# A change to a kernel

A Trainium2 kernel in raw Bass. Each change is traced through the code before it is run; then its result is given, and at the end why.

## The inputs

From the reference program:

~~~python
kernel_name = 'mk_sandwich_d2_jaxref_r8_7b5e5b'
~~~

The reference program's inputs, by name, type and shape:

~~~text
L0_attn_x: float32 [8, 256, 128]
L0_attn_w_qkv: float32 [384, 128]
L0_attn_w_out: float32 [128, 128]
L0_attn_b_out: float32 [128]
L0_attn_norm_g: float32 [1, 16, 1, 1]
L0_attn_norm_b: float32 [1, 16, 1, 1]
L0_ffn_Wqkv: float32 [6, 128, 3072]
L0_ffn_q_scale: float32 [6, 64]
L0_ffn_k_scale: float32 [6, 64]
L0_ffn_Wo: float32 [6, 1024, 128]
L0_ffn_ln_g: float32 [6, 128]
L0_ffn_ln_b: float32 [6, 128]
L0_ffn_W1: float32 [6, 128, 682]
L0_ffn_b1: float32 [6, 682]
L0_ffn_W2: float32 [6, 341, 128]
L0_ffn_b2: float32 [6, 128]
L1_attn_Wq: float32 [128, 128]
L1_attn_Wk: float32 [128, 128]
L1_attn_Wv: float32 [128, 128]
L1_attn_Wo: float32 [128, 128]
L1_attn_rel_emb: float32 [32, 16]
L1_ffn_gate_w: float32 [128, 8]
L1_ffn_gate_b: float32 [8]
L1_ffn_w1: float32 [8, 128, 512]
L1_ffn_b1: float32 [8, 512]
L1_ffn_w2: float32 [8, 512, 128]
L1_ffn_b2: float32 [8, 128]
~~~

## The kernel

This version passes the check below. Parts that the changes do not touch are left out, as marked.

~~~python
from contextlib import ExitStack
import concourse.bass as bass
from concourse import mybir
from concourse.alu_op_type import AluOpType as ALU
ACT = mybir.ActivationFunctionType
F32 = mybir.dt.float32
BF16 = mybir.dt.bfloat16
AX = mybir.AxisListType.X
P = 128
B, S, DIM, H = 8, 256, 128, 16
TOK = B * S
DEPTH = 6
ITEMS = DEPTH * B
DH = 64
PAIRS = H // 2
WIN = 32
NW = S // WIN
FF = int(DIM * 4 * 2 / 3)
# ... lines 19 to 34 left out
LN_S4 = LN_S3 + 3 * B
# ... lines 36 to 42 left out
JOBS = [job for y in range(4)
        for job in ((0, range(y, H, 4)), (1, range(y, H // 2, 4)), (1, range(H // 2 + y, H, 4)))]
NJ = len(JOBS)
LAG = 4
GATE_OPS, TAIL_OPS = 13, 6
def wait(eng, s, value):
    if not isinstance(value, int) or value > 0:
        eng.wait_ge(s, value)
def build(nc, a, out):
    ctx = ExitStack()
    with ctx:
        def sb(name, shape, dt=F32):
            return ctx.enter_context(nc.sbuf_tensor(name, shape, dt))
        def sem(name):
            return ctx.enter_context(nc.semaphore(name))
        bank = [ctx.enter_context(nc.psum_tensor(f"bank{i}", [P, 512], F32)) for i in range(3)]
        quad = ctx.enter_context(nc.psum_tensor("quad", [P, 4, 512], F32))
        sbank, obank = quad[:, 0:2, :], quad[:, 2:4, :]
        bank += [sbank[:, 0, :], sbank[:, 1, :]]
        lnbank = ctx.enter_context(nc.psum_tensor("lnbank", [P, 512], F32))
# ... lines 63 to 67 left out
        ident, onesm, blk = const("ident"), const("onesm"), const("blk")
        ident_bf = cbf[:, 0:P]
        maskv = cbf[:, P:].rearrange("p (r n) -> p r n", r=2)
        X = sb("X", [P, B, S])
        Z = sb("Z", [P, B, S])
        qk = sb("qk", [P, 16, 512])
# ... lines 74 to 97 left out
        qn = work[:, 1]
        t1 = work[:, 2]
        t2 = work[:, 3]
        rot = qk[:, 0:8, :]
        qT = sb("qT", [P, PAIRS, S])
        kT = sb("kT", [P, PAIRS, KW])
        vp = sb("vp", [P, NW, PAIRS, VB])
        mx = sb("mx", [P, 2, PAIRS])
        rd = sb("rd", [P, 2, PAIRS])
        aoT = sb("aoT", [P, PAIRS, S])
        ge = sb("ge", [P, 3, S])
        hT = sb("hT", [P, 3, S])
        vflat = vp[:, :, :, :].rearrange("p w q n -> p (w q n)")
        qTf = qT[:, :, :].rearrange("p a t -> p (a t)")
        aoTf = aoT[:, :, :].rearrange("p a t -> p (a t)")
        kTf = kT[:, :, :].rearrange("p a t -> p (a t)")
# ... lines 114 to 120 left out
        bias = sb("bias", [P, H, S])
        sh = sb("sh", [P, 2, 512])
        px = sb("px", [P, 2, 512])
        pT = sb("pT", [P, 2, 512])
        ao = sb("ao", [P, 2, 512])
# ... lines 126 to 140 left out
        mw2 = [f[:, 0:NE * EF // 2].rearrange("p (e c n) -> p e c n", e=NE // 2, c=4) for f in (kTf, tabf)]
        relv = sb("relv", [WIN, H])
        uh = sb("uh", [H, 384])
        relu_dram = nc.dram_tensor("rel_by_distance", [H, 384], F32)
        s3w = wqk[:, 0:5 * P]
# ... lines 146 to 157 stand in the diff
        mb1 = sb("mb1", [P, NE, 4])
        mb2 = sb("mb2", [P, NE, DIM])
        s4xn = (t1[:, 0, :], lnt[:, :])
        s4x = ao[:, 0, :]
        s4xt = (t1[:, 1, :], aoTf[:, 0:512])
# ... lines 163 to 166 left out
        cmp1, cmp2, cmp3 = (ge[:, i, :].rearrange("p (i n) -> p i n", i=4) for i in range(3))
# ... lines 168 to 179 left out
        ld_tables = sem("ld_tables")
        ld_const, ld_x, ld_s1, ld_vec = sem("ld_const"), sem("ld_x"), sem("ld_s1"), sem("ld_vec")
        ld_qk = [[sem(f"ld_{n}{half}") for half in range(2)] for n in "qk"]
        ld_v = sem("ld_v")
        ld_o, ld_w1, ld_w2 = sem("ld_o"), sem("ld_w1"), sem("ld_w2")
        ld_s3, ld_s4, ld_gate = sem("ld_s3"), sem("ld_s4"), sem("ld_gate")
        rel_in = sem("rel_in")
        stored = sem("stored")
        vp_cleared = sem("vp_cleared")
        cleared, tab_done, masks_cast = sem("cleared"), sem("tab_done"), sem("masks_cast")
        ln_mean, ln_d, ln_sq, ln_var, ln_eps, ln_rstd, ln_wide, ln_done = (
            sem("ln_" + n) for n in ("mean", "d", "sq", "var", "eps", "rstd", "wide", "done"))
        s1 = {n: sem("s1_" + n) for n in ("wt", "wts", "xt", "x", "qkv", "sb", "kv", "sb2", "g", "bd", "u", "pr", "n2",
                                          "n2m", "nr", "rn", "qg", "o", "os", "y", "ys", "x1")}
        z_ready = sem("z_ready")
        xs_ready = sem("xs_ready")
        p_full, v_full, t_full = sem("p_full"), sem("v_full"), sem("t_full")
        v_even = [sem("v_even0"), sem("v_even1")]
        v_done, t_done = sem("v_done"), sem("t_done")
        sq_done, n2_raw, n2_done, rn_done = sem("sq_done"), sem("n2_raw"), sem("n2_done"), sem("rn_done")
        parts_done, sum_done, rot_done = sem("parts_done"), sem("sum_done"), sem("rot_done")
        sc_full, po_full, hd_full, ct_full = sem("sc_full"), sem("po_full"), sem("hd_full"), sem("ct_full")
        mx_done, sh_done, px_done = sem("mx_done"), sem("sh_done"), sem("px_done")
        seeded = sem("seeded")
        pt_full, pt_done = sem("pt_full"), sem("pt_done")
        ot_full, ot_done = sem("ot_full"), sem("ot_done")
# ... lines 206 to 213 stand in the diff
        s1bank = bank + [obank[:, 0, :], obank[:, 1, :], lnbank]
        def group(stream, j):
            return stream[:, 2 * j:2 * j + 2, :].rearrange("p b t -> p (b t)")
        block = ctx.enter_context(nc.Block())
        @block.sync
        def _(sp):
# ... lines 220 to 233 left out
            def load_qk(l, kind, half):
                lo = kind * H * DH + half * 512
                sp.dma_start(wqk[:, lo:lo + 512], a["L0_ffn_Wqkv"][l, :, lo:lo + 512]).then_inc(ld_qk[kind][half], 16)
# ... lines 237 to 255 left out
            for half, t in ((0, b1a), (1, b1g)):
                for c in range(3):
                    n = P if c < 2 else FFR
                    lo = half * FF + c * P
                    sp.dma_start(t[0:n, c, :], a["L0_ffn_b1"][:, lo:lo + n].rearrange("l p -> p l"), allow_slow_non_contiguous=True).then_inc(ld_vec, 16)
            sp.wait_ge(s3["ub"], 1)
# ... lines 262 to 268 left out
            def load_xs(t, b, odd):
                if t < B:
                    sp.wait_ge(ln_done, unit1(b // 2, 2) + 1)
                else:
                    wait(sp, z_ready, t + 1)
# ... lines 274 to 276 left out
            def spread_values(t, j, slot):
                w = 2 * j + 2 * slot
                for o in range(2):
                    rows = slice(64 * o + WIN * slot, 64 * o + WIN * slot + WIN)
# ... lines 281 to 342 left out
        def _(pe):
            def ln_mean_pe(src, w, u, b=lnbank):
                wait(pe, ln_done, u)
                nc.tensor.matmul(b[:, 0:w], onesm, src, start=True, stop=True).then_inc(ln_mean, 1)
            def ln_var_pe(w, u, b=lnbank):
                pe.wait_ge(ln_sq, u + 1)
                for i in range(w // P):
                    mm = nc.tensor.matmul(b[:, 2 * i:2 * i + 2], lnsq[:, i * P:i * P + P], onesm[:, 0:2], start=True, stop=True)
                mm.then_inc(ln_var, 1)
# ... lines 352 to 448 left out
            def projection(t, s, odd):
                r, half, kind = s // 4, (s // 2) % 2, s % 2
# ... lines 451 to 457 left out
                lo = kind * H * DH + half * 512
# ... lines 459 to 478 left out
            def scores(i, k):
# ... lines 480 to 482 left out
                for q in range(4):
                    for w in range(4):
                        lo = r * P + w * WIN
# ... lines 486 to 493 left out
            def turn_probs(i, k):
                pe.wait_ge(px_done, 4 * i + k + 1)
                wait(pe, ao_done, 4 * i + k)
# ... lines 497 to 499 left out
            def weigh(i, k):
# ... lines 501 to 504 left out
                wait(pe, ao_done, 4 * i + k)
                wait(pe, ot_done, 4 * i + k)
# ... lines 507 to 528 left out
            def hidden(i, c):
                if c == 0:
                    pe.wait_ge(ffn_in, i + 1)
                    pe.wait_ge(ld_w1, (i // B) * 16 + 16)
                else:
                    pe.wait_ge(h_done, 3 * i + c)
                n = P if c < 2 else FFR
                for half in range(2):
                    mm = nc.tensor.matmul(bank[2][0:n, half * S:half * S + S], w1[:, half * FF + c * P:half * FF + c * P + n],
                                          lnt[:, S:2 * S], start=True, stop=True)
                mm.then_inc(hd_full, 1)
            def contract(i):
                pe.wait_ge(h_done, 3 * i + 3)
                pe.wait_ge(ld_w2, (i // B) * 32 + 32)
                for c in range(3):
                    mm = nc.tensor.matmul(bank[2][:, 0:S], w2[:, c, :], hT[:, c, :], start=(c == 0), stop=(c == 2))
                mm.then_inc(ct_full, 1)
            def step(t, odd, p0, p1, p2, p3=True):
                i, f = t - 1, t - 2
                for s in range(8):
                    if p0:
                        projection(t, s, odd)
                    if s >= LAG and p0:
                        turn(t, s - LAG, s)
                    if s < LAG and p1:
# ... lines 554 to 561 stand in the diff
                        scores(t, 0)
                    if s in (2, 4, 6) and p1:
                        turn_out(i, s // 2 - 1)
                    if s == 0 and p2:
                        turn_out(f, 3)
                    if s % 2 == 0 and p1:
                        turn_probs(i, s // 2)
                    if s % 2 == 1 and p1:
                        weigh(i, s // 2)
                    if s in (3, 5, 7) and p0:
                        values(t, s // 2 - 1, odd)
                    if s == 1 and p1:
                        values(i, 3, 1 - odd)
                    if s == 0 and p2:
                        project_out(f)
                    if s == 1 and p2:
                        pe.wait_ge(xf_ready, f + 1)
# ... lines 579 to 584 stand in the diff
                        contract(f)
            pe.wait_ge(masks_cast, 1)
            pe.wait_ge(ln_done, LN_S2)
            nc.tensor.matmul(bank[3][:, :], ident_bf, maskv[:, 0, :], start=True, stop=True)
            nc.tensor.matmul(bank[4][:, :], ident_bf, maskv[:, 0, :], start=True, stop=True).then_inc(seeded, 1)
# ... lines 590 to 598 left out
            def project3(b, k, u):
                wait(pe, s3["part"], 2 * b + k)
                if k == 0:
                    pe.wait_ge(ln_done, u + 2)
                if k < 2:
                    for n in range(2):
                        mm = nc.tensor.matmul(lnbank[:, n * S:n * S + S], s3w[:, (2 * k + n) * P:(2 * k + n) * P + P], s3xn,
                                              start=True, stop=True)
                else:
                    for n in range(2):
                        mm = nc.tensor.matmul(lnbank[:, n * P:n * P + P], s3xn[:, n * P:n * P + P], s3w[:, 4 * P:5 * P],
                                              start=True, stop=True)
                mm.then_inc(s3["proj"], 1)
# ... lines 612 to 618 stand in the diff
                    pe.wait_ge(z_ready, b + (ITEMS + 1))
                    wait(pe, s3["v"], b)
                    ln_mean_pe(Z[:, b, :], S, u)
                if slot in (1, 4):
                    ln_var_pe(S, u + slot // 4)
                if slot in (2, 5):
                    ln_wide_pe(S, u + slot // 5)
                if slot == 3:
                    pe.wait_ge(x2_ready, b + 1)
# ... lines 628 to 705 stand in the diff
            def norm_input(g, slot):
                if g < B // 2:
                    if slot == 1:
                        ln_mean_pe(group(X, g), 512, g + LN_S4)
                    if slot == 2:
                        ln_var_pe(512, g + LN_S4)
                    if slot == 3:
                        ln_wide_pe(512, g + LN_S4)
            def up(g, e, c):
                n = 4 * e + c
                wait(pe, s4["relu"], 4 * NE * g + n - 1)
                nc.tensor.matmul(bank[2 + n % 2][:, :], mw1[:, e, c * P:c * P + P], s4xn[g % 2], start=True,
                                 stop=True).then_inc(s4["hf"], 1)
            def down(g, e):
                pe.wait_ge(s4["relu"], 4 * NE * g + 4 * e + 4)
                wait(pe, s4["ofr"], NE * g + e - 1)
# ... lines 722 to 729 left out
            for g in range(B // 2):
                pe.wait_ge(ln_done, g + (LN_S4 + 1))
# ... lines 732 to 747 left out
        def _(act):
# ... lines 749 to 753 left out
            nc.scalar.copy(w1t, bank[1][:, :]).then_inc(s1["wts"], 1)
# ... lines 755 to 758 left out
            def visit1(j, k):
                one, two = s1bank[2 * j], s1bank[2 * j + 1]
                if k == 0:
                    act.wait_ge(s1["xt"], j + 1)
                    nc.scalar.copy(group(X, j), one[:, :]).then_inc(s1["x"], 1)
# ... lines 764 to 775 left out
                if k == 10:
                    act.wait_ge(s1["o"], j + 1)
                    for bb in range(2):
                        last = nc.scalar.activation(s1a[j][:, bb * 256:bb * 256 + 256], one[:, bb * 256:bb * 256 + 256],
# ... lines 780 to 795 left out
            def take_turned(i, c, s):
                r, half, kind = c // 4, (c // 2) % 2, c % 2
# ... lines 798 to 801 left out
                if kind == 0:
                    last = nc.scalar.copy(qT[:, pairs, r * P:r * P + P], src)
                else:
                    lo = WIN + r * P
                    last = nc.scalar.copy(kT[:, pairs, lo:lo + P], src)
# ... lines 807 to 815 left out
            def take_out(i, k):
                r, g = k // 2, k % 2
                act.wait_ge(ot_full, 4 * i + k + 1)
                if k == 0:
                    wait(act, po_full, i)
                nc.scalar.copy(aoT[:, 4 * g:4 * g + 4, r * P:r * P + P],
                               obank[:, 1, :].rearrange("p (a n) -> p a n", a=4)).then_inc(ot_done, 1)
            def gelu(i, c):
                n = P if c < 2 else FFR
                act.wait_ge(hd_full, 3 * i + c + 1)
                nc.scalar.activation(ge[0:n, c, :], bank[2][0:n, S:2 * S], ACT.Gelu,
                                     bias=b1g[0:n, c, bass.ds(i // B, 1)]).then_inc(ge_done, 1)
            def step(t, odd, p0, p1, p2, p3=True):
                i, f = t - 1, t - 2
                for s in range(8):
# ... lines 831 to 844 left out
                    if s == 1 and p2:
                        act.wait_ge(z1_done, f + 1)
                        nc.scalar.copy(xf[0:64, :], Z[0:64, f % B, :])
                        nc.scalar.copy(xf[64:P, 1:S], Z[64:P, f % B, 0:S - 1]).then_inc(xf_ready, 1)
# ... lines 849 to 871 left out
            def prepare(b, odd, slot, u):
                if slot in (0, 3):
                    ln_sq_act(S, u + slot // 3)
                if slot == 8:
                    act.wait_ge(s3["proj"], 3 * b + 3)
                    wait(act, s3["pv"], NJ * b - NJ)
# ... lines 878 to 917 stand in the diff
            step3(0, 0, True, False)
            for b in range(1, B - 2, 2):
# ... lines 920 to 926 stand in the diff
                if g < B // 2:
                    wait(act, s4["xt"], g)
                    nc.scalar.copy(s4x, group(X, g)).then_inc(s4["xc"], 1)
            def squares_out(g):
# ... lines 931 to 933 left out
            ln_sq_act(512, LN_S4)
            token_sources(0)
            for g in range(B // 2):
# ... lines 937 to 939 left out
                nc.scalar.copy(s4xt[g % 2], bank[1][:, :]).then_inc(s4["xts"], 1)
                act.wait_ge(s4["d"], GATE_OPS * g + 3)
                nc.scalar.activation(pe_[:, :, :], lh[:, :, :], ACT.Exp).then_inc(s4["ex"], 1)
                for n in range(4 * NE):
                    act.wait_ge(s4["hf"], 4 * NE * g + n + 1)
                    nc.scalar.activation(h1[:, (n // 4) % 2, n % 4, :], bank[2 + n % 2][:, :], ACT.Relu,
                                         bias=mb1[:, n // 4, n % 4:n % 4 + 1]).then_inc(s4["relu"], 1)
# ... lines 947 to 952 left out
        def _(dve):
            tt, red = nc.vector.tensor_tensor, nc.vector.tensor_reduce
            def ln_d_dve(src, w, u, b=lnbank):
                dve.wait_ge(ln_mean, u + 1)
                tt(lnd[:, 0:w], src, b[:, 0:w], ALU.subtract).then_inc(ln_d, 1)
            def ln_eps_dve(w, u, b=lnbank):
                dve.wait_ge(ln_var, u + 1)
                nc.vector.tensor_scalar(lnv[:, 0:w // P], b[:, 0:2 * (w // P)].rearrange("p (i o) -> p i o", o=2)[:, :, 0],
                                        1e-5, None, ALU.add).then_inc(ln_eps, 1)
            def ln_out_dve(dst, w, u, b=lnbank):
                dve.wait_ge(ln_wide, u + 1)
                tt(dst, lnd[:, 0:w], b[:, 0:w], ALU.mult).then_inc(ln_done, 1)
# ... lines 965 to 975 left out
            tt(uh[:, :], bank[2][0:H, 0:384], const("neg")[0:H, :], ALU.add).then_inc(s3["ub"], 1)
# ... lines 977 to 979 left out
            def eps1(j, n, b):
                dve.wait_ge(ln_var, unit1(j, n) + 1)
                nc.vector.tensor_scalar(s1lnv[:, j, :], b[:, 0:8].rearrange("p (i o) -> p i o", o=2)[:, :, 0],
                                        1e-5, None, ALU.add).then_inc(ln_eps, 1)
# ... lines 984 to 1027 left out
            def tables(k):
                scale = scales[:, k, :, :]
                tt(tab[:, :, 2 * k, :, :], rotc[:, 2 * k].unsqueeze(1).broadcast_to([P, DEPTH, 2, DH]),
                   scale.unsqueeze(2).broadcast_to([P, DEPTH, 2, DH]), ALU.mult)
                for lo, other in ((0, DH // 2), (DH // 2, 0)):
                    last = tt(tab[:, :, 2 * k + 1, :, lo:lo + DH // 2],
# ... lines 1034 to 1051 left out
            def heads(ap):
# ... lines 1053 to 1063 left out
            def norms(t, m):
                lo = square_of(2 * m)
                wait(dve, rn_done, 4 * t + m - 1)
                red(n2[:, m % 2, :], qk[:, lo:lo + 2, :].rearrange("p a (h d) -> p (a h) d", d=DH), AX, ALU.add).then_inc(n2_raw, 1)
            def by_pair(ap):
                return ap.rearrange("p (q o n) -> p o q n", o=2, n=DH)
            def shift_scores(i, k):
# ... lines 1071 to 1073 left out
                red(m, sc, AX, ALU.max).then_inc(mx_done, 1)
                dve.wait_ge(mx_done, 4 * i + k + 1)
                wait(dve, px_done, 4 * i + k - 1)
                tt(by_pair(sh[:, k % 2, :]), sc, m.unsqueeze(3).broadcast_to([P, 2, 4, DH]), ALU.subtract).then_inc(sh_done, 1)
# ... lines 1078 to 1083 left out
            def divide_out(i, k):
# ... lines 1085 to 1088 left out
                nc.vector.reciprocal(r, o[:, :, :, DH]).then_inc(rd_done, 1)
                dve.wait_ge(rd_done, 4 * i + k + 1)
                wait(dve, ot_full, 4 * i + k - 1)
                tt(by_pair(ao[:, b, :]), o[:, :, :, 0:DH], r.unsqueeze(3).broadcast_to([P, 2, 4, DH]),
                   ALU.mult).then_inc(ao_done, 1)
            def add_attention(i):
                dve.wait_ge(po_full, i + 1)
                z = Z[:, i % B, :]
                tt(z, z, bank[2][:, 0:S], ALU.add).then_inc(z1_done, 1)
            def scale_norm(i):
                l = bass.ds(i // B, 1)
                ln_out_dve(lnt[:, 0:S], S, LN_S2 + i, bank[2])
                dve.wait_ge(ln_done, i + (LN_S2 + 1))
                nc.vector.tensor_scalar(lnt[:, S:2 * S], lnt[:, 0:S], lng[:, l], lnb[:, l], ALU.mult, ALU.add).then_inc(ffn_in, 1)
            def gate(i, c):
# ... lines 1104 to 1106 left out
                nc.vector.scalar_tensor_tensor(out=hT[0:n, c, :], in0=bank[2][0:n, 0:S], scalar=b1a[0:n, c, l],
                                               in1=ge[0:n, c, :], op0=ALU.add, op1=ALU.mult).then_inc(h_done, 1)
            def add_feed_forward(i):
                dve.wait_ge(ct_full, i + 1)
                z = Z[:, i % B, :]
                nc.vector.scalar_tensor_tensor(out=z, in0=bank[2][:, 0:S], scalar=b2c[:, bass.ds(i // B, 1)], in1=z, op0=ALU.add,
                                               op1=ALU.add).then_inc(z_ready, 1)
            def step(t, odd, p0, p1, p2, p3=True):
                i, f = t - 1, t - 2
                for s in range(8):
                    if s == 0 and p3:
                        add_feed_forward(t - 3)
                    if s == 1 and p2:
                        add_attention(f)
                    if s == 3 and p2:
                        ln_eps_dve(S, LN_S2 + f, bank[2])
                    if s == 2 and p2:
                        ln_d_dve(xf[:, :], S, LN_S2 + f, bank[2])
                    if s == 7 and p2:
# ... lines 1126 to 1137 stand in the diff
                        seed(t, 0)
                    if s % 2 == 1 and p0:
                        norms(t, s // 2)
                    if s == 5 and p2:
                        gate(f, 0)
                    if s % 2 == 1 and p1:
# ... lines 1144 to 1154 left out
            def prepare(b, odd, slot, u):
# ... lines 1156 to 1160 left out
                if slot == 2:
                    ln_out_dve(lnt[:, 0:S], S, u)
                    dve.wait_ge(ln_done, u + 1)
                    tt(x, x, lnt[:, 0:S], ALU.add).then_inc(x2_ready, 1)
# ... lines 1165 to 1167 left out
                if slot == 5:
                    wait(dve, s3["v"], b)
                    ln_out_dve(s3xn, S, u + 1)
                if slot in (6, 7):
                    n = slot - 6
                    dve.wait_ge(s3["proj"], 3 * b + n + 1)
                    tt(s3part[:, n, :], lnbank[:, :], const("rope")[:, 512 * n:512 * n + 512], ALU.mult).then_inc(s3["part"], 1)
                    dve.wait_ge(s3["part"], 2 * b + n + 1)
                    if n == 0:
                        wait(dve, s3["qm"], b)
# ... lines 1178 to 1220 stand in the diff
            step3(0, 0, True, False)
            for b in range(1, B - 2, 2):
# ... lines 1223 to 1229 stand in the diff
            def norm_input(g, slot):
                if g < B // 2:
                    if slot == 0:
                        ln_d_dve(group(X, g), 512, g + LN_S4)
                    if slot == 1:
                        ln_eps_dve(512, g + LN_S4)
                    if slot == 2:
                        ln_out_dve(s4xn[g % 2], 512, g + LN_S4)
# ... lines 1238 to 1291 left out
            for g in range(B // 2):
# ... lines 1293 to 1300 left out
                for e in range(NE):
# ... lines 1302 to 1306 left out
                    wait(dve, s4["acc"], (NE - 1) * g + (max(e - 2, 1) if e >= 2 else 0))
# ... lines 1308 to 1314 left out
        def _(pool):
# ... lines 1316 to 1318 left out
            def rotate(t, m):
                pair = rot[:, 2 * m:2 * m + 2, :]
                lo = swapped_of(2 * m)
# ... lines 1322 to 1325 left out
                tt(direct, direct, swapped, ALU.add).then_inc(sum_done, 1)
# ... lines 1327 to 1333 left out
                tt(whole, whole, rn[:, m % 2, :].unsqueeze(2).broadcast_to([P, H, DH]), ALU.mult).then_inc(rot_done, 1)
# ... lines 1335 to 1358 left out
            nc.gpsimd.memset(qTf[:, 0:4 * H * WIN], 0.0)
            pool.wait_ge(ld_s3, 16 * 7)
            for k in (0, 2):
                src = s3w[:, k * P:k * P + P].rearrange("p (h o d) -> p h o d", o=2, d=HD // 2)
                dst = s3w[:, k * P + P:k * P + 2 * P].rearrange("p (h o d) -> p h o d", o=2, d=HD // 2)
                nc.gpsimd.tensor_scalar(dst[:, :, 0, :], src[:, :, 1, :], -1.0, None, ALU.mult)
                last = nc.gpsimd.tensor_copy(dst[:, :, 1, :], src[:, :, 0, :])
# ... lines 1366 to 1372 stand in the diff
                              const("headm").unsqueeze(2).broadcast_to([P, 4, P]), ALU.mult)
                last.then_inc(s3["qm"], 1)
            def step3(b, next_batch, batch_before):
                u = 3 * b + (LN_S3 + 1)
                if next_batch:
                    for n in range(2):
                        inverse_deviations(S, (u if batch_before else LN_S3 + 2) + n)
                    mask_q(b + 1, (b + 1) % 2)
                if batch_before:
# ... lines 1382 to 1394 left out
            for g in range(B // 2):
# ... lines 1396 to 1398 left out
                tt(acc[:, :], oms[:, 0, :], oms[:, 1, :], ALU.add).then_inc(s4["acc"], 1)
                if g + 1 < B // 2:
                    inverse_deviations(512, g + 1 + LN_S4)
                for e in range(2, NE):
                    pool.wait_ge(s4["om"], NE * g + e + 1)
                    pool.wait_ge(s4["acc"], (NE - 1) * g + e - 1)
                    tt(acc[:, :], acc[:, :], oms[:, e % 2, :], ALU.add).then_inc(s4["acc"], 1)
            root(B // 2 - 1)
def constants():
# ... lines 1408 to 1416 left out
    half = np.arange(0, DH, 2, dtype=f)
# ... lines 1418 to 1423 left out
    scale = base[None, :] ** power[:, None]
    scale = np.concatenate([scale, scale], -1).astype(f)
# ... lines 1426 to 1450 left out
    hidden = np.where((key > q) | (key < q - WIN), -1e30, 0.0)
# ... lines 1452 to 1455 left out
    first[0:WIN] = np.tile(own_first(np.where(key < 0, -1e30, hidden)), (1, PAIRS))
# ... lines 1457 to 1477 left out
~~~

## The check

Each version is built for the chip and then run in the instruction-level simulator with its race detector on. The run must end, and the outputs must be finite and agree with the reference within bounds. A version can fail by a data race, a semaphore race, a deadlock, NaN or inf, wrong values, a read of memory that it has not written, or a refusal by the build. The simulator fills memory that was never written with NaN and refuses most reads of bytes that still belong to an earlier tile.

## Change 1, to the kernel above

~~~diff
--- before.py
+++ after.py
@@ -146,12 +146,15 @@
         s3wo = wv[:, 0:4 * P].rearrange("p (g n) -> p g n", g=4)
         s3xn = t1[:, 0, 0:S]
         s3part = qn
-        dn, rdn = (sb(n, [P, 2, 4]) for n in ("dn", "rdn"))
+        dn, rdn = (sb(n, [P, 2, 2, 2, 4]) for n in ("dn", "rdn"))
         s3q, s3k = t1[:, 1, 0:S], (t1[:, 1, S:2 * S], t1[:, 0, S:2 * S])
         qm = rotf[:, 0:8 * S].rearrange("p (o y t) -> p o y t", o=2, y=4)
         vs = qTf[:, 0:4 * H * WIN].rearrange("p (o i h n) -> p o i h n", o=2, i=2, h=H)
         s3ot = aoTf[:, 0:4 * S].rearrange("p (y t) -> p y t", y=4)
         s3y = aoTf[:, 4 * S:5 * S]
+        s3px = (px[:, 0, :], px[:, 1, :], ao[:, 0, :])
+        s3raw = [t.rearrange("p c t -> p (c t)")[:, 0:2 * S] for t in (ge[:, :, :], hT[:, :, :])]
+        turned = (bank[2][:, :].rearrange("p (q n) -> p q n", q=4), quad[:, :, 3 * P:4 * P])
         mw1 = vflat[:, 0:NE * EF].rearrange("p (e f) -> p e f", e=NE)
         gw = sb("gw", [P, NE])
         gb = sb("gb", [P, NE])
@@ -206,8 +209,8 @@
         o_full, rd_done, ao_done = sem("o_full"), sem("rd_done"), sem("ao_done")
         z1_done, xf_ready, ffn_in = sem("z1_done"), sem("xf_ready"), sem("ffn_in")
         ge_done, h_done = sem("ge_done"), sem("h_done")
-        s3 = {n: sem("s3_" + n) for n in ("w", "proj", "part", "qk", "qm", "v", "full", "add", "mx", "px", "pn", "rdn",
-                                          "ptf", "pts", "pv", "ot", "y", "ys", "u", "ub")}
+        s3 = {n: sem("s3_" + n) for n in ("w", "proj", "part", "qk", "qm", "v", "full", "mx", "px", "rdn", "raw",
+                                          "rdw", "ptf", "pts", "pv", "ot", "y", "ys", "u", "ub")}
         x2_ready, x3_ready = sem("x2_ready"), sem("x3_ready")
         s4 = {n: sem("s4_" + n) for n in ("gate", "xc", "xt", "xts", "d", "ex", "hf", "relu", "of", "ofr", "om", "acc",
                                           "ysq", "t", "rs", "out")}
@@ -554,8 +557,8 @@
                         turn(i, s + 8 - LAG, s, not p0)
                     if s == 4 and p2:
                         ln_wide_pe(S, LN_S2 + f, bank[2])
-                    if s in (5, 6) and p2:
-                        hidden(f, s - 5)
+                    if s == 6 and p2:
+                        hidden(f, 1)
                     if s in (0, 2, 4) and p1:
                         scores(i, s // 2 + 1)
                     if s == 6 and p0:
@@ -579,6 +582,8 @@
                         ln_mean_pe(xf[:, :], S, LN_S2 + f, bank[2])
                     if s == 2 and p2:
                         ln_var_pe(S, LN_S2 + f, bank[2])
+                    if s == 5 and p2:
+                        hidden(f, 0)
                     if s == 6 and p2:
                         hidden(f, 2)
                     if s == 7 and p2:
@@ -612,7 +617,7 @@
             def out3(b):
                 pe.wait_ge(s3["ot"], 2 * b + 2)
                 for g in range(4):
-                    mm = nc.tensor.matmul(lnbank[:, 0:S], s3wo[:, g, :], s3ot[:, g, :], start=(g == 0), stop=(g == 3))
+                    mm = nc.tensor.matmul(lnbank[:, S:2 * S], s3wo[:, g, :], s3ot[:, g, :], start=(g == 0), stop=(g == 3))
                 mm.then_inc(s3["y"], 1)
             def prepare(b, slot, u):
                 if slot == 0:
@@ -628,78 +633,98 @@
                     ln_mean_pe(X[:, b, :], S, u + 1)
                 if slot in (6, 7, 8):
                     project3(b, slot - 6, u)
-            def finish(b, slot, u, after_v):
-                if slot == 9:
-                    pe.wait_ge(s3["v"], b + 3 if after_v else B)
+            def finish(b, slot, u):
+                if slot == 8:
+                    wait(pe, s3["part"], min(2 * b + 4, 2 * B))
                     pe.wait_ge(ln_done, u)
                     out3(b)
+                if slot == 9:
+                    pe.wait_ge(s3["ys"], b + 1)
+                    wait(pe, s3["v"], min(b + 2, B))
+                    ln_mean_pe(s3y, S, u)
                 if slot == 10:
-                    pe.wait_ge(s3["ys"], b + 1)
-                    ln_mean_pe(s3y, S, u)
+                    ln_var_pe(S, u)
                 if slot == 11:
-                    ln_var_pe(S, u)
-                if slot == 12:
                     ln_wide_pe(S, u)
-            def scores3(b, odd, y):
-                if y == 0:
+            def scores3(b, odd, y, r):
+                if y == 0 and r == 0:
                     pe.wait_ge(s3["qk"], 2 * b + 2)
                     pe.wait_ge(s3["qm"], b + 1)
-                wait(pe, s3["add"], NJ * b + 3 * y)
-                for r in range(2):
-                    w = P * (r + 1)
-                    for g in range(4):
-                        rows = slice(WIN * g, WIN * g + WIN)
-                        mm = nc.tensor.matmul(quad[:, g, P * r:P * r + w], qm[rows, odd, y, r * P:r * P + P],
-                                              s3k[odd][rows, 0:w], start=True, stop=True)
+                wait(pe, s3["mx"], NJ * b + 3 * y - (0 if r else 2))
+                w = P * (r + 1)
+                for g in range(4):
+                    rows = slice(WIN * g, WIN * g + WIN)
+                    mm = nc.tensor.matmul(quad[:, g, P * r:P * r + w], qm[rows, odd, y, r * P:r * P + P],
+                                          s3k[odd][rows, 0:w], start=True, stop=True)
                 mm.then_inc(s3["full"], 1)
-            def attend(b, odd, m):
-                if 2 <= m <= NJ + 1:
-                    n = m - 2
-                    pe.wait_ge(s3["pn"], NJ * b + n + 1)
-                    wait(pe, s3["pts"], NJ * b + n)
-                    for q in range(4):
-                        mm = nc.tensor.transpose(bank[2][:, q * P:q * P + P], px[:, n % 2, q * P:q * P + P], ident)
-                    mm.then_inc(s3["ptf"], 1)
-                if m >= 3:
-                    n = m - 3
-                    r, heads = JOBS[n]
-                    y = n // 3
-                    pe.wait_ge(s3["pts"], NJ * b + n + 1)
-                    if n == 0:
-                        pe.wait_ge(s3["v"], b + 1)
-                    if n in (0, 6):
-                        wait(pe, s3["ot"], 2 * b - 1 + n // 6)
-                    lo = (y % 2) * S + r * P
-                    for kb in range(r + 1):
-                        for x, h in enumerate(heads):
-                            row, q = WIN * (h // 4), x * (r + 1) + kb
-                            mm = nc.tensor.matmul(bank[y // 2][row:row + WIN, lo:lo + P], vs[:, odd, kb, h, :],
-                                                  pT[:, n % 2, q * P:q * P + P], start=(kb == 0), stop=(kb == r))
-                    mm.then_inc(s3["pv"], 1)
+            def turn3(n):
+                pe.wait_ge(s3["px"], n + 1)
+                wait(pe, s3["pts"], n - 1)
+                for q in range(4):
+                    mm = nc.tensor.transpose(turned[n % 2][:, q, :], s3px[n % 3][:, q * P:q * P + P], ident)
+                mm.then_inc(s3["ptf"], 1)
+            def weigh3(n):
+                b, m = n // NJ, n % NJ
+                r, heads = JOBS[m]
+                y = m // 3
+                pe.wait_ge(s3["pts"], n + 1)
+                if m == 0:
+                    pe.wait_ge(s3["v"], b + 1)
+                if m in (0, 6):
+                    wait(pe, s3["ot"], 2 * b - 1 + m // 6)
+                lo = (y % 2) * S + r * P
+                for kb in range(r + 1):
+                    for x, h in enumerate(heads):
+                        row, q = WIN * (h // 4), x * (r + 1) + kb
+                        mm = nc.tensor.matmul(bank[y // 2][row:row + WIN, lo:lo + P], vs[:, b % 2, kb, h, :],
+                                              pT[:, n % 2, q * P:q * P + P], start=(kb == 0), stop=(kb == r))
+                mm.then_inc(s3["pv"], 1)
+            def spread_inverses(b, half):
+                pe.wait_ge(s3["rdn"], 2 * b + half + 1)
+                pe.wait_ge(s3["raw"], 2 * b + half + 1)
+                for y in range(2):
+                    for r in range(2):
+                        lo = y * S + r * P
+                        for g in range(4):
+                            mm = nc.tensor.matmul(bank[half][WIN * g:WIN * g + WIN, lo:lo + P],
+                                                  rdn[:, half, y, r, g:g + 1].broadcast_to([P, WIN]), ident, start=True, stop=True)
+                mm.then_inc(s3["rdw"], 1)
             def step3(b, odd, next_batch, batch_before):
                 u = 3 * b + (LN_S3 + 1)
-                for m in range(NJ + 3):
-                    attend(b, odd, m)
+                for m in range(NJ if next_batch else NJ + 4):
+                    n = NJ * b + m
+                    if 2 <= n <= NJ * B + 1:
+                        turn3(n - 2)
+                    if m in (0, 3, 6, 9):
+                        scores3(b, odd, m // 3, 1)
+                    if m in (1, 4, 7):
+                        scores3(b, odd, m // 3 + 1, 0)
+                    if m == 10 and next_batch:
+                        scores3(b + 1, 1 - odd, 0, 0)
+                    if 3 <= n <= NJ * B + 2:
+                        weigh3(n - 3)
                     if next_batch:
                         prepare(b + 1, m, u if batch_before else LN_S3 + 2)
                     if batch_before:
-                        finish(b - 1, m, u + 2 if next_batch else u, next_batch)
-                    if m in (2, 5, 8):
-                        scores3(b, odd, m // 3 + 1)
-                    if m == NJ + 2 and next_batch:
-                        scores3(b + 1, 1 - odd, 0)
+                        finish(b - 1, m, u + 2 if next_batch else u)
+                    if m == 3 and batch_before:
+                        spread_inverses(b - 1, 1)
+                    if m == 9:
+                        spread_inverses(b, 0)
+                    if m == 15:
+                        spread_inverses(b, 1)
             pe.wait_ge(ld_s3, 16 * 7)
             pe.wait_ge(s3["w"], 1)
             for slot in range(9):
                 prepare(0, slot, LN_S3)
-            scores3(0, 0, 0)
+            scores3(0, 0, 0, 0)
             step3(0, 0, True, False)
             for b in range(1, B - 2, 2):
                 step3(b, 1, True, True)
                 step3(b + 1, 0, True, True)
             step3(B - 1, 1, False, True)
-            for slot in range(9, 13):
-                finish(B - 1, slot, LN_S4 - 1, False)
+            for slot in range(8, 12):
+                finish(B - 1, slot, LN_S4 - 1)
             pe.wait_ge(ld_gate, 64)
             pe.wait_ge(ld_s4, 16 * (NE + 1))
             pe.wait_ge(x3_ready, B)
@@ -878,40 +903,50 @@
                     nc.scalar.copy(vs[:, odd, :, :, 0:HD], lnbank[:, 0:2 * P].rearrange("p (i h d) -> p i h d", i=2, h=H))\
                         .then_inc(s3["v"], 1)
             def finish(b, slot, u):
+                if slot == 8:
+                    act.wait_ge(s3["y"], b + 1)
+                    nc.scalar.copy(s3y, lnbank[:, S:2 * S]).then_inc(s3["ys"], 1)
                 if slot == 9:
-                    act.wait_ge(s3["y"], b + 1)
-                    nc.scalar.copy(s3y, lnbank[:, 0:S]).then_inc(s3["ys"], 1)
-                if slot == 10:
                     ln_sq_act(S, u)
-            def attend(b, m):
-                if 2 <= m <= NJ + 1:
-                    act.wait_ge(s3["ptf"], NJ * b + m - 1)
-                    wait(act, s3["pv"], NJ * b + m - 3)
-                    nc.scalar.copy(pT[:, m % 2, :], bank[2][:, :]).then_inc(s3["pts"], 1)
-                if m < NJ:
-                    r, heads = JOBS[m]
-                    w = P * (r + 1)
-                    act.wait_ge(s3["mx"], NJ * b + m + 1)
-                    wait(act, s3["ptf"], NJ * b + m - 1)
-                    for n in range(len(heads)):
-                        last = nc.scalar.activation(px[:, m % 2, n * w:n * w + w], sh[:, m % 2, n * w:n * w + w], ACT.Exp,
-                                                    bias=mx[:, m % 2, n:n + 1], accum_out=dn[:, m % 2, n:n + 1])
-                    last.then_inc(s3["px"], 1)
-            def take_out3(b, odd, n):
-                act.wait_ge(s3["pv"], NJ * b + 6 * n + 6)
-                wait(act, s3["y"], b)
-                nc.scalar.copy(aoTf[:, 512 * n:512 * n + 512].rearrange("p (c t) -> p c t", c=4),
-                               bank[n][:, :].rearrange("p (c t) -> p c t", c=4)[:, :, ::-1]).then_inc(s3["ot"], 1)
+            def take_turned3(n):
+                act.wait_ge(s3["ptf"], n + 1)
+                wait(act, s3["pv"], n - 1)
+                nc.scalar.copy(pT[:, n % 2, :].rearrange("p (q n) -> p q n", q=4), turned[n % 2]).then_inc(s3["pts"], 1)
+            def exps3(b, m):
+                n = NJ * b + m
+                r, heads = JOBS[m]
+                w = P * (r + 1)
+                act.wait_ge(s3["mx"], n + 1)
+                wait(act, s3["ptf"], n - 2)
+                if m in (0, 6):
+                    wait(act, s3["rdn"], 2 * b - 1 + m // 6)
+                for x, h in enumerate(heads):
+                    g = h // 4
+                    last = nc.scalar.activation(s3px[n % 3][:, x * w:x * w + w], sh[:, n % 2, x * w:x * w + w], ACT.Exp,
+                                                bias=mx[:, n % 2, x:x + 1], scale=-1.0,
+                                                accum_out=dn[:, m // 6, (m // 3) % 2, r, g:g + 1])
+                last.then_inc(s3["px"], 1)
+            def take_raw(b, half):
+                act.wait_ge(s3["pv"], NJ * b + 6 * half + 6)
+                wait(act, s3["ot"], 2 * b - 1 + half)
+                nc.scalar.copy(s3raw[half].rearrange("p (c t) -> p c t", c=4),
+                               bank[half][:, :].rearrange("p (c t) -> p c t", c=4)[:, :, ::-1]).then_inc(s3["raw"], 1)
             def step3(b, odd, next_batch, batch_before):
                 u = 3 * b + (LN_S3 + 1)
-                for m in range(NJ + 3):
-                    attend(b, m)
+                for m in range(NJ if next_batch else NJ + 3):
+                    n = NJ * b + m
                     if next_batch:
                         prepare(b + 1, 1 - odd, m, u if batch_before else LN_S3 + 2)
                     if batch_before:
                         finish(b - 1, m, u + 2 if next_batch else u)
-                    if m in (10, 14):
-                        take_out3(b, odd, m // 14)
+                    if m < NJ:
+                        exps3(b, m)
+                    if 2 <= n <= NJ * B + 1:
+                        take_turned3(n - 2)
+                    if m == 2 and batch_before:
+                        take_raw(b - 1, 1)
+                    if m in (8, 14):
+                        take_raw(b, m // 14)
             act.wait_ge(s3["w"], 1)
             for slot in range(9):
                 prepare(0, 0, slot, LN_S3)
@@ -920,7 +955,7 @@
                 step3(b, 1, True, True)
                 step3(b + 1, 0, True, True)
             step3(B - 1, 1, False, True)
-            for slot in range(9, 13):
+            for slot in range(8, 12):
                 finish(B - 1, slot, LN_S4 - 1)
             act.wait_ge(ld_gate, 64)
             def token_sources(g):
@@ -1126,12 +1161,13 @@
                         gate(f, 2)
                     if p0:
                         parts(t, s)
-                    if s == 4 and p2:
-                        scale_norm(f)
                     if s == 6 and p2:
                         gate(f, 1)
                     if s in (0, 2, 4) and p1:
                         shift_scores(i, s // 2 + 1)
+                    if s == 4 and p2:
+                        scale_norm(f)
+                    if s in (0, 2, 4) and p1:
                         seed(i, s // 2 + 1)
                     if s == 6 and p0:
                         shift_scores(t, 0)
@@ -1178,43 +1214,53 @@
                     tt((s3q, s3k[odd])[n], s3part[:, n, 0:S], s3part[:, n, S:2 * S], ALU.add).then_inc(s3["qk"], 1)
             def finish(b, slot, u):
                 x = X[:, b, :]
+                if slot == 9:
+                    ln_d_dve(s3y, S, u)
                 if slot == 10:
-                    ln_d_dve(s3y, S, u)
+                    ln_eps_dve(S, u)
                 if slot == 11:
-                    ln_eps_dve(S, u)
-                if slot == 12:
                     ln_out_dve(lnt[:, 0:S], S, u)
                     dve.wait_ge(ln_done, u + 1)
                     tt(x, x, lnt[:, 0:S], ALU.add).then_inc(x3_ready, 1)
-            def attend(b, m):
-                r, hs = JOBS[m]
+            def shift3(b, m):
+                n = NJ * b + m
+                r, heads = JOBS[m]
                 w = P * (r + 1)
-                dve.wait_ge(s3["full"], 4 * b + m // 3 + 1)
-                wait(dve, s3["px"], NJ * b + m - 1)
-                part = sh[:, m % 2, :].rearrange("p (h n) -> p h n", n=w)
-                groups = (slice(0, 4), slice(0, 2), slice(2, 4))[m % 3]
-                tt(part, quad[:, groups, P * r:P * r + w], bias[:, hs[0]:hs[-1] + 1:4, S - w:S], ALU.add).then_inc(s3["add"], 1)
-                dve.wait_ge(s3["add"], NJ * b + m + 1)
-                red(mx[:, m % 2, 0:len(hs)], part, AX, ALU.max, negate=True).then_inc(s3["mx"], 1)
-            def normalise3(b, m):
-                r, hs = JOBS[m]
-                n = len(hs)
-                dve.wait_ge(s3["px"], NJ * b + m + 1)
-                nc.vector.reciprocal(rdn[:, m % 2, 0:n], dn[:, m % 2, 0:n]).then_inc(s3["rdn"], 1)
-                dve.wait_ge(s3["rdn"], NJ * b + m + 1)
-                part = px[:, m % 2, :].rearrange("p (h n) -> p h n", h=n)
-                tt(part, part, rdn[:, m % 2, 0:n].unsqueeze(2).broadcast_to([P, n, P * (r + 1)]), ALU.mult).then_inc(s3["pn"], 1)
+                dve.wait_ge(s3["full"], 8 * b + 2 * (m // 3) + r + 1)
+                wait(dve, s3["px"], n - 1)
+                for x, h in enumerate(heads):
+                    last = nc.vector.tensor_tensor_reduce(out=sh[:, n % 2, x * w:x * w + w], in0=quad[:, h // 4, P * r:P * r + w],
+                                                          in1=bias[:, h, S - w:S], scale=-1.0, scalar=3e38, op0=ALU.add,
+                                                          op1=ALU.min, accum_out=mx[:, n % 2, x:x + 1])
+                last.then_inc(s3["mx"], 1)
+            def invert(b, half):
+                dve.wait_ge(s3["px"], NJ * b + 6 * half + 6)
+                wait(dve, s3["rdw"], 2 * b - 1 + half)
+                flat = [t[:, half].rearrange("p y r g -> p (y r g)") for t in (rdn, dn)]
+                nc.vector.reciprocal(flat[0], flat[1]).then_inc(s3["rdn"], 1)
+            def divide3(b, half):
+                dve.wait_ge(s3["rdw"], 2 * b + half + 1)
+                wait(dve, s3["y"], b)
+                tt(aoTf[:, 512 * half:512 * half + 512].rearrange("p (c t) -> p c t", c=4),
+                   s3raw[half].rearrange("p (c t) -> p c t", c=4),
+                   bank[half][:, :].rearrange("p (c t) -> p c t", c=4)[:, :, ::-1], ALU.mult).then_inc(s3["ot"], 1)
             def step3(b, odd, next_batch, batch_before):
                 u = 3 * b + (LN_S3 + 1)
-                for m in range(NJ + 3):
+                for m in range(NJ if next_batch else NJ + 4):
                     if m < NJ:
-                        attend(b, m)
-                    if 1 <= m <= NJ:
-                        normalise3(b, m - 1)
+                        shift3(b, m)
+                    if m == 2 and batch_before:
+                        invert(b - 1, 1)
+                    if m in (8, 14):
+                        invert(b, m // 14)
                     if next_batch:
                         prepare(b + 1, 1 - odd, m, u if batch_before else LN_S3 + 2)
                     if batch_before:
                         finish(b - 1, m, u + 2 if next_batch else u)
+                    if m == 3 and batch_before:
+                        divide3(b - 1, 1)
+                    if m in (9, 15):
+                        divide3(b, m // 15)
             dve.wait_ge(rel_in, 16)
             for slot in range(9):
                 prepare(0, 0, slot, LN_S3)
@@ -1223,7 +1269,7 @@
                 step3(b, 1, True, True)
                 step3(b + 1, 0, True, True)
             step3(B - 1, 1, False, True)
-            for slot in range(9, 13):
+            for slot in range(8, 12):
                 finish(B - 1, slot, LN_S4 - 1)
             dve.wait_ge(ld_gate, 64)
             dve.wait_ge(x3_ready, B)
@@ -1366,7 +1412,7 @@
             last.then_inc(s3["w"], 1)
             def mask_q(b, odd):
                 pool.wait_ge(s3["qk"], 2 * b + 1)
-                wait(pool, s3["full"], 4 * b - 4)
+                wait(pool, s3["full"], 8 * b - 8)
                 for r in range(2):
                     back = s3q.rearrange("p (r t) -> p r t", r=2)[:, r, ::-1]
                     last = tt(qm[:, odd, :, r * P:r * P + P], back.unsqueeze(1).broadcast_to([P, 4, P]),
~~~

### Trace

1. Hunks in order.
- Buffers: `dn`, `rdn` grow to [P,2,2,2,4]; new `s3px` (px0, px1, ao0), `s3raw` (first 512 columns of `ge`, `hT`), `turned` (`bank[2]`, `quad[:, :, 384:512]`).
- Semaphores: `add`, `pn` go; `raw`, `rdw` come; the count is unchanged.
- PE stage 2: `hidden(f, 0)` moves later inside s == 5.
- `out3` writes `lnbank[:, S:2S]`.
- PE stage 3: `finish` one slot earlier; `scores3` split by r; `turn3`, `weigh3`, `spread_inverses`; the loop runs 12 slots, 16 for the last batch.
- ACT: `finish`, `take_turned3`, `exps3`, `take_raw`; final range 8..11.
- DVE stage 2: `scale_norm` moves behind `shift_scores`.
- DVE stage 3: `shift3`, `invert`, `divide3`; final range 8..11.
- Pool: `full` wait becomes 8b − 8.

2. Layout of `quad`. Scores for r = 0 fill columns 0:128 of `quad[:, g]`, r = 1 fills 128:384, and `turned[1]` takes 384:512. The bytes are disjoint, but each `quad[:, g]` is 512 fp32, one whole bank. `bank[3]` and `bank[4]` alias `quad[:, 0]` and `quad[:, 1]`; `bank[2]` is separate. The Trainium skill, "PSUM — Partial Sum Buffer", states that two engines on one bank and quadrant at once collide, at disjoint columns too, read against read included. Every user of `quad` here spans 128 partitions, so each pair of engines needs an order.

3. Users of the four `quad` banks, with NJ = 12 and n = 12b + m.
- PE writes: `scores3(.., r=1)` at m = 0, 3, 6, 9; `scores3(.., r=0)` at m = 1, 4, 7, 10; `turn3(j)` for odd j, at slot j + 2.
- DVE reads: `shift3` job m; banks 0–3 for m % 3 = 0, banks 0–1 for m % 3 = 1, banks 2–3 for m % 3 = 2 (`h // 4`).
- ACT reads: `take_turned3(j)` for odd j, all four banks.

4. Is `scores3(0, 0, 0, 1)` ordered against `shift3(0, 0)`? PE issues `scores3(0, 0, 0, 0)` before the loop, giving `full` = 1. At m = 0 no `turn3` runs (n < 2), and the next call is `scores3(b, odd, 0, 1)`. Its one wait is `wait(pe, s3["mx"], NJ * b + 3 * y - (0 if r else 2))` = 0, which `wait` drops. PE at once writes `quad[:, g, 128:384]`. DVE job 0 waits `full >= 8*0 + 0 + 0 + 1` = 1 and `px >= -1` (dropped), then reads `quad[:, g, 0:128]`. Both start on the same event and no semaphore links them: a PE write and a DVE read in banks 0–3. The old code incremented `full` once after both r, and held the next scores on `add >= 3y`, after all reads.

5. Middle trips. At m = 1, `scores3(0, 0, 1, 0)` waits `mx >= 3 - 2` = 1, job 0 done, then writes columns 0:128 of all banks. DVE job 1 waits `full >= 2` and reads banks 0–1 at 128:384; job 2 reads banks 2–3. Nothing orders them against that write. At m = 3, `scores3(0, 0, 1, 1)` waits `mx >= 3`; job 3 waits `full >= 3` and `px >= 2`, so it can overlap the write again. For b = 7, m = 9: `mx >= 93` releases PE while job 93 reads. The byte hazards are closed by these waits; the bank hazard recurs for every y.

6. `turned[1]`. `turn3(1)` at m = 3 waits `px >= 2`, and `pts >= 0` is dropped. It writes 384:512 of all four banks while job 2 (`px >= 1`) or job 3 may read. `take_turned3(1)` waits `ptf >= 2`, then ACT reads the banks, while PE goes on to `scores3(.., 1, 1)` on `mx >= 3` only. PE write, ACT read and DVE read can all meet. The reuse of the bytes is held: `turn3(n)` waits `pts >= n - 1`, the copy of job n − 2.

7. `s3px`, `sh`, `mx`, `pT`. `exps3` waits `ptf >= n - 2`, turn n − 3 done, matching three slots. `shift3` waits `px >= n - 1` before rewriting slot n % 2. `take_turned3` waits `pv >= n - 1`. Job 2 first writes `ao0` before `turn3(2)` reads it on `px >= 3`. These close.

8. `bank[0]`, `bank[1]`, k = 2b + half. The chain is weigh, `take_raw` (`pv >= 12b + 6half + 6`), `spread_inverses` (`raw`, `rdn >= k + 1`), `divide3` (`rdw >= k + 1`), next weigh (`ot >= k - 1`). `take_raw` waits `ot >= k - 1` before reusing `s3raw`. `invert` waits `rdw >= k - 1`; `exps3` waits `rdn >= k - 1` at m = 0, 6. All 16 entries of `dn[:, half]` are written: four by each r = 0 job, two by each r = 1 job. Raw and spread values are both reversed by `::-1`, so they match. The outputs start at partitions 0, 32, 64, 96, a legal column tile; `rdn` is an SBUF operand with dim 0 intact. Whether the builder takes a step-0 stationary operand, the Trainium skill does not say.

9. Deadlock check. `take_raw(0, 0)` at ACT m = 8 needs `pv >= 6`: `weigh3(5)` at PE slot 8 needs `pts >= 6`, given at ACT slot 7. `take_raw(b-1, 1)` at m = 2 needs `weigh3(12b - 1)`, PE slot 2, fed from ACT slot 1. `weigh3(12b)` at m = 3 needs `ot >= 2b - 1`, given at m = 9 of the batch before. `weigh3(12b + 6)` needs `ot >= 2b`, from DVE m = 3. `out3(b-1)` at m = 8 needs the same value. Last batch: turns end at n = 97 (job 95), weigh at 98, `take_raw` m = 14, spread and divide m = 15. No cycle appears.

10. `lnbank`. `project3(b+1, 2)` and `out3(b-1)` both sit in slot 8, at columns 0:256 and 256:512, each with `start=True`; the first group is closed, so cleared bits do no harm. ACT reads 0:256 on `proj >= 3b + 6` while PE may still run `out3` into the same bank: `out3` waits `part`, `ln_done`, `ot`, and no longer `v`. That is one more unordered same-bank pair, met from b = 1. `ln_mean_pe(s3y)` is held by `ys` and `v`.

11. Values. `shift3` gives sh = −(score + bias) and mx = its minimum; `exp(-sh + mx)` equals exp(score − max). One PSUM input per DVE instruction holds in `shift3` and `divide3`. Pool: `full >= 8b - 8` covers all eight increments of batch b − 2, the last reader of `qm[:, odd]`.

12. Stage 2 moves. `hidden(f, 0)` still waits `ffn_in`, and `scale_norm` still waits `ln_wide`. The bodies of `shift_scores` and `seed` are partly left out; the printed waits form no cycle.

13. Weighing. Counts, values and byte reuse close. The same-bank accesses of steps 4–6 and 10 have no ordering on any schedule, and the first is met at b = 0, m = 0: PE writing `quad[:, g, 128:384]` against DVE reading `quad[:, g, 0:128]`. The residual doubt is whether the detector tracks PSUM by bank or only by byte; by byte alone this version would pass. The forecast is a data race of the PSUM bank conflict kind.

Verdict before the run: it fails with a data race (chance of passing: 36 in 100).

### Result

The version failed with a data race.

~~~text
PsumBankConflict: PSUM bank conflict (core 0): DVE READ(quad) and the earlier PE WRITE(quad) both use PSUM bank 3, partitions 0-31, and nothing orders them: the earlier instruction is PE instruction #17412 and engine DVE is only synchronized with PE instructions through #17411.
Prior Instruction I-22735 :  PE Matmult out=[dt.float32@quad_set+128:[[2048, 128], [1, 256]]] in=[dt.float32@qk_set+6912:[[8192, 32], [1, 256]], dt.float32@qk_set+128:[[8192, 32], [1, 128]]] start_tensor_calc=True stop_tensor_calc=True tile_size=(32, 128) tile_position=(0, 0) 
Current Instruction I-37121 : DVE TENSOR_TENSOR_REDUCE_ADD_MIN wait:S[s3_full]>=1 out=[dt.float32@sh_set:[[1024, 128], [1, 128]], dt.float32@mx_set:[[16, 128], [1, 1]]] in=[dt.float32@quad_set:[[2048, 128], [1, 128]], dt.float32@bias_set+128:[[4096, 128], [1, 128]], 300000000000000000000000000000000000000, -1] isa_opcode=174 verify=True op_name=TENSOR_TENSOR_REDUCE_ADD_MIN rd1_en=True subdim=0 shape=CustomDveShape.TTSS imm2=0.0 row=1 perf_max=0 stateful=False 
~~~

## Trying a fix

Step 4 found this: PE #17412 is the first matmul of `scores3(0, 0, 0, 1)`, released by a zero wait, and the DVE's `s3_full >= 1` counts only through #17411. Steps 5, 6 and 10 name the same slip for later scores, `turned[1]` and `lnbank`; all are mended.

~~~diff
--- before.py
+++ after.py
@@ -155,5 +155,5 @@
         s3px = (px[:, 0, :], px[:, 1, :], ao[:, 0, :])
         s3raw = [t.rearrange("p c t -> p (c t)")[:, 0:2 * S] for t in (ge[:, :, :], hT[:, :, :])]
-        turned = (bank[2][:, :].rearrange("p (q n) -> p q n", q=4), quad[:, :, 3 * P:4 * P])
+        turned = bank[2][:, :].rearrange("p (q n) -> p q n", q=4)
         mw1 = vflat[:, 0:NE * EF].rearrange("p (e f) -> p e f", e=NE)
         gw = sb("gw", [P, NE])
@@ -636,4 +636,5 @@
             def finish(b, slot, u):
                 if slot == 8:
+                    wait(pe, s3["v"], min(b + 3, B))
                     wait(pe, s3["part"], min(2 * b + 4, 2 * B))
                     pe.wait_ge(ln_done, u)
@@ -651,5 +652,5 @@
                     pe.wait_ge(s3["qk"], 2 * b + 2)
                     pe.wait_ge(s3["qm"], b + 1)
-                wait(pe, s3["mx"], NJ * b + 3 * y - (0 if r else 2))
+                wait(pe, s3["mx"], NJ * b + 3 * y)
                 w = P * (r + 1)
                 for g in range(4):
@@ -660,7 +661,7 @@
             def turn3(n):
                 pe.wait_ge(s3["px"], n + 1)
-                wait(pe, s3["pts"], n - 1)
+                wait(pe, s3["pts"], n)
                 for q in range(4):
-                    mm = nc.tensor.transpose(turned[n % 2][:, q, :], s3px[n % 3][:, q * P:q * P + P], ident)
+                    mm = nc.tensor.transpose(turned[:, q, :], s3px[n % 3][:, q * P:q * P + P], ident)
                 mm.then_inc(s3["ptf"], 1)
             def weigh3(n):
@@ -697,9 +698,6 @@
                         turn3(n - 2)
                     if m in (0, 3, 6, 9):
+                        scores3(b, odd, m // 3, 0)
                         scores3(b, odd, m // 3, 1)
-                    if m in (1, 4, 7):
-                        scores3(b, odd, m // 3 + 1, 0)
-                    if m == 10 and next_batch:
-                        scores3(b + 1, 1 - odd, 0, 0)
                     if 3 <= n <= NJ * B + 2:
                         weigh3(n - 3)
@@ -718,5 +716,4 @@
             for slot in range(9):
                 prepare(0, slot, LN_S3)
-            scores3(0, 0, 0, 0)
             step3(0, 0, True, False)
             for b in range(1, B - 2, 2):
@@ -912,5 +909,5 @@
                 act.wait_ge(s3["ptf"], n + 1)
                 wait(act, s3["pv"], n - 1)
-                nc.scalar.copy(pT[:, n % 2, :].rearrange("p (q n) -> p q n", q=4), turned[n % 2]).then_inc(s3["pts"], 1)
+                nc.scalar.copy(pT[:, n % 2, :].rearrange("p (q n) -> p q n", q=4), turned).then_inc(s3["pts"], 1)
             def exps3(b, m):
                 n = NJ * b + m
@@ -1227,5 +1224,5 @@
                 r, heads = JOBS[m]
                 w = P * (r + 1)
-                dve.wait_ge(s3["full"], 8 * b + 2 * (m // 3) + r + 1)
+                dve.wait_ge(s3["full"], 8 * b + 2 * (m // 3) + 2)
                 wait(dve, s3["px"], n - 1)
                 for x, h in enumerate(heads):
~~~

PE now writes both score parts only after every DVE read of the previous y, and the DVE reads after both. Turned blocks use `bank[2]` alone, guarded by `pts >= n`, and `out3` follows the ACT copy counted by `v`. Each new wait looks to an earlier slot, or in slot 8 to an ACT copy fed by an earlier PE line, so no cycle appears. Left-out stage 2 bodies and the step-0 stationary operand remain the doubt. Chance of passing: 77 in 100.

The patched version passed the check.

The run confirms the printed waits in the simulator; the patched version was not run on a chip. It cures the fault: in stage 3 only PE and the DVE still use the `quad` banks, and their accesses alternate by `full` and `mx`. It gives up the early r = 0 scores and the second `turned` buffer. The forecast's "Each new wait looks to an earlier slot" is false of `full`: at m = 0, 3, 6, 9 PE meets it in the same slot. The `v` wait before `out3` was not tested alone.

## Why change 1 failed

The rule comes from the Trainium skill, "PSUM — Partial Sum Buffer": two engines must be ordered per bank and quadrant, not per address. On a chip such an overlap raises `PSUM_COLLISION` and the reader mostly gets wrong data (not run).

The original kernel was protected by one `full` increment after both r, by the `add` wait, by turning in `bank[2]` alone, and by the `v` wait before `out3`.

The trace in hindsight. The forecast of a data race was right. Step 4 decided it, naming the pair that the message reports.

Step 10 is false in part: of "held by `ys` and `v`", only `ys` is true. In `step3(b)` the slot 9 wait is `v >= b + 1`, while the slot 8 copy out of `lnbank[:, 0:256]` brings `v` to b + 2. In the failing version that copy is covered by `ys`, since ACT runs `prepare` before `finish` in slot 8, and also by `weigh3`'s `pts >= 12b + 7` at PE slot 9. The patched version waits for b + 2 already before `out3`.

The result settles step 13's doubt: the detector tracks banks. It settles step 8's: the build took the broadcast `rdn` operand. Step 11 assumed what `scale=-1.0` does, and step 12 rested on left-out lines; the patched version keeps both and passes, in the simulator only. The conflicts of steps 5, 6 and 10 were mended together with the first and never reported by a run of their own.

To carry over. When a change splits a matmul group's completion increment, or packs a second user into free columns of a PSUM tensor, map each slice to its 2 KiB bank. Then check that every pair of engines on that bank and quadrant is ordered by a wait, starting with the first trip, where waits of 0 are dropped.
